# A change to a kernel

A Trainium2 kernel in raw Bass. Each change is traced through the code before it is run; then its result is given, and at the end why.

## The inputs

From the reference program:

~~~python
kernel_name = 'mk_flamingo_gated_d1_seqx_r8_f0e491'
~~~

The reference program's inputs, by name, type and shape:

~~~text
x: float32 [4, 256, 256]
ctx_512: float32 [4, 256, 64]
g_xattn: float32 [1]
g_ffn: float32 [1]
L0_xattn_q_norm_w: float32 [256]
L0_xattn_k_norm_w: float32 [64]
L0_xattn_w_out: float32 [256, 256]
L0_ffn_wq: float32 [256, 2048]
L0_ffn_bq: float32 [2048]
L0_ffn_wk: float32 [256, 2048]
L0_ffn_bk: float32 [2048]
L0_ffn_wv: float32 [256, 2048]
L0_ffn_bv: float32 [2048]
L0_ffn_wo: float32 [2048, 256]
L0_ffn_bo: float32 [256]
L0_ffn_ln1_w: float32 [256]
L0_ffn_ln1_b: float32 [256]
L0_ffn_ln2_w: float32 [256]
L0_ffn_ln2_b: float32 [256]
L0_ffn_w_gate: float32 [256, 4]
L0_ffn_we1: float32 [4, 256, 256]
L0_ffn_be1: float32 [4, 256]
L0_ffn_we2: float32 [4, 256, 256]
L0_ffn_be2: float32 [4, 256]
~~~

## The kernel

This version passes the check below. Parts that the changes do not touch are left out, as marked.

~~~python
from contextlib import ExitStack
import numpy as np
import concourse.bass as bass
from concourse import mybir
F32 = mybir.dt.float32
F32R = mybir.dt.float32r
BF16 = mybir.dt.bfloat16
I32 = mybir.dt.int32
ALU = mybir.AluOpType
ACT = mybir.ActivationFunctionType
AX = mybir.AxisListType
P = 128
B, S, D = 4, 256, 256
NT = B * S // P
KT = D // P
# ... lines 16 to 19 left out
H, HD = 16, 128
NP = H // 2
U = 2 * B
NU = NP * U
# ... lines 24 to 29 stand in the diff
C_ID, C_MASK, C_XCOS, C_XSIN, C_RCOSQ, C_RSINQ, C_RCOSK, C_RSINK, C_TIE = 0, 128, 384, 416, 448, 704, 960, 1216, 1472
C_END = 1488
# ... lines 32 to 38 stand in the diff
        def ps(name, shape=(P, 512), dt=F32):
            return stack.enter_context(nc.psum_tensor(name, list(shape), dt))
        def sem(name):
            return stack.enter_context(nc.semaphore(name))
        x_sb = sb("x_sb", [P, NT, D])
        ctx_sb = sb("ctx_sb", [P, NT, 64])
# ... lines 45 to 49 left out
        w_out_sb = sb("w_out_sb", [P, KT, D])
        w_gate_sb = sb("w_gate_sb", [P, KT, E])
        be2_sb = sb("be2_sb", [E, D])
        yacc = sb("yacc", [P, NT, D])
        hH = sb("hH", [P, KT, NT * P], F32R)
        hL = sb("hL", [P, KT, NT * P], F32R)
        mv = sb("mv", [P, NT, 2])
        bnst = sb("bnst", [P, NT, 6])
        small = sb("small", [P, 160])
# ... lines 59 to 66 left out
        woL = sb("woL", [P, 2, D], F32R)
# ... lines 68 to 71 left out
        QT = sb("QT", [P, 4, NT * P])
        V = sb("V", [P, NT, 256])
# ... lines 74 to 78 left out
        o_parts = sb("o_parts", [P, 2, 1024], F32R)
        oH = o_parts[:, 0, :].rearrange("p (m r n) -> p m r n", m=2, r=2)
# ... lines 81 to 86 stand in the diff
        we2L = weL[:, 2048:4096].rearrange("p (e n) -> p e n", e=NE)
        G = sb("G", [P, 2, 512])
# ... lines 89 to 91 left out
        combT = sb("combT", [E, NT, P])
        qn = sb("qn", [P, 2, D])
        kpack = V[:, :, :].rearrange("p t n -> p (t n)").bitcast(BF16).rearrange("p (n s d) -> p n s d", s=XS, d=XD)
        qpack = sb("qpack", [P, 2, 2, 8, XS, XD], BF16)
        kT = sb("kT", [P, B, XG, 256], BF16)
        qT = qk_room[:, :, :].rearrange("p a n -> p (a n)").bitcast(BF16).rearrange("p (x t h n) -> p x t h n", x=2, t=2, h=8)
# ... lines 98 to 106 stand in the diff
        rden = sb("rden", [P, 2, XH])
        WKC = sb("WKC", [P, 2, 64])
        WKS = sb("WKS", [P, 2, 64])
        kf = yacc[:, 0:2, :].rearrange("p t n -> p (t n)").rearrange("p (t n) -> p t n", t=NT)
        kf2 = yacc[:, 2:4, :].rearrange("p t n -> p (t n)").rearrange("p (t n) -> p t n", t=NT)
        kr = yacc[:, 4:6, :].rearrange("p t n -> p (t n)").rearrange("p (t n) -> p t n", t=NT)
        nh = sb("nh", [P, 2, D])
        hT = sm[:, :, :].rearrange("p a n -> p (a n)")[:, 0:512].rearrange("p (k n) -> p k n", k=KT)
        bank = [ps(f"bank{n}") for n in range(8)]
        S_B = bank[0:2]
        PT_B = bank[2:4]
        O_B = bank[4:6]
        M_B = bank[6:8]
        ident = cst_sb[:, C_ID:C_ID + P]
        ident_bf = bf_sb[:, 0:P]
        mask_bf = bf_sb[:, P:2 * P]
# ... lines 123 to 129 stand in the diff
        s = {n: sem(n) for n in names.split()}
        def wait(eng, name, value):
            eng.wait_ge(s[name], value)
        x_v = x.rearrange("b (t p) d -> p (b t) d", p=P)
        ctx_v = ctx_in.rearrange("b (t p) d -> p (b t) d", p=P)
# ... lines 135 to 138 left out
        M6, M7 = [("Q", 0, 0, 0), ("Q", 0, 0, 1)], [("K", b) for b in range(B)]
        for b in range(B):
            M6 += [("Q", b, 1, 0), ("Q", b, 1, 1)] + ([("OT", b - 1)] if b else [])
            M6 += [("Q", b + 1, 0, 0), ("Q", b + 1, 0, 1)] if b + 1 < B else []
            M7 += [("PJ", b), ("NT", b)]
        M6 += [("OT", B - 1)]
# ... lines 145 to 152 stand in the diff
                step(0, j)
            with eng.Fori(1, NP - peeled) as i:
                for j in range(U):
                    step(i, j)
            for i in range(NP - peeled, NP):
                for j in range(U):
                    step(i, j)
            for j in range(4):
                step(NP, j)
        def unit(i, j, lag):
            if not isinstance(i, int):
# ... lines 164 to 169 left out
        def pt_copy(eng, p):
            eng.wait_ge(s["pt_pe"], p + 1)
            if p >= 2:
                eng.wait_ge(s["pv_pe"], p - 1)
            copy = eng.tensor_copy if eng is nc.vector else eng.copy
            copy(PTs[:, p % 2, :], PT_B[p % 2][:, :]).then_inc(s[copier(p)[0]], 1)
        h2T = QT[:, 0:2, :]
        bank_bf = [bank[n][:, :].bitcast(BF16) for n in (6, 7)]
        block = stack.enter_context(nc.Block())
        @block.sync
        def _(sp):
            sp.dma_start(cst_sb[:, :], cst).then_inc(s["d_cst"], 16)
            sp.dma_start(ctx_sb[:, :, :], ctx_v).then_inc(s["d_ctx"], 16)
            sp.dma_start(rows_sb[:, :], rows.to_broadcast([P, R_END])).then_inc(s["d_rows"], 16)
            for b in range(B):
                sp.dma_start(x_sb[:, 2 * b:2 * b + 2, :], x_v[:, 2 * b:2 * b + 2, :]).then_inc(s[f"d_x{b}"], 16)
            sp.dma_start(cols_sb[:, :], cols).then_inc(s["d_cols"], 16)
# ... lines 187 to 197 stand in the diff
            sp.wait_ge(s["wo_ready"], 1)
            sp.dma_start(stgo[:, :, :], wo[1]).then_inc(s["d_wo"], 16)
            def swap(n, q):
                sp.wait_ge(s["chunk_f"], n + 1)
                sp.dma_start(qk_sw[0:64, q, :], qk_f[64:128, q, :]).then_inc(s[f"d_sw{q}"], 16)
                sp.dma_start(qk_sw[64:128, q, :], qk_f[0:64, q, :]).then_inc(s[f"d_sw{q}"], 16)
            for n in range(LEAD):
                swap(n, n % 2)
            def step(i, j):
                if unit(i, j, -LEAD):
                    swap(U * i + j + LEAD, j % 2)
            steps(sp, step)
            for b in range(B):
                sp.wait_ge(s["c_fin"], b + 1)
                sp.dma_start(out_v[:, 2 * b:2 * b + 2, :], yacc[:, 2 * b:2 * b + 2, :]).then_inc(s["d_out"], 16)
            sp.wait_ge(s["d_out"], 16 * B)
        @block.gpsimd
        def _(pool):
            seq = [0]
            def link(ins):
                seq[0] += 1
                ins.then_inc(s["pool_seq"], 1)
                pool.wait_ge(s["pool_seq"], seq[0])
# ... lines 221 to 242 left out
            def prep(b, X):
                if X == 0:
                    pool.wait_ge(s["qn_ready"], b + 1)
                if b:
                    pool.wait_ge(s["m6_pe"], m6["Q", b - 1, X, 1] + 1)
                qv = qn[:, :, X * P:(X + 1) * P]
                q4 = qv.rearrange("p t (h d) -> p t h d", d=XD)
                g4 = qf2[:, :].rearrange("p (t h d) -> p t h d", t=2, d=XD)
                w4 = WS[:, X, :, :].rearrange("p t (h d) -> p t h d", d=XD)
                pool.tensor_tensor(qf[:, :].rearrange("p (t n) -> p t n", t=2), qv, WC[:, X, :, :], ALU.mult)
                for t in range(2):
                    pool.tensor_tensor(g4[:, t, :, 0:8], q4[:, t, :, 8:16], w4[:, t, :, 0:8], ALU.mult)
                    last = pool.tensor_tensor(g4[:, t, :, 8:16], q4[:, t, :, 0:8], w4[:, t, :, 8:16], ALU.mult)
                link(last)
                link(pool.tensor_tensor(qf[:, :], qf[:, :], qf2[:, :], ALU.add))
                part = qpack[:, X, :, :, :, :].rearrange("p t h s d -> p (t h) s d")
                f = qf[:, :].rearrange("p (n d) -> p n d", d=XD)
                r = qr[:, :].rearrange("p (n d) -> p n d", d=XD)
                link(pool.tensor_copy(part[:, :, 0, :], f))
                link(pool.tensor_tensor(r, f, part[:, :, 0, :], ALU.subtract))
                link(pool.tensor_copy(part[:, :, 3, :], r))
                link(pool.tensor_tensor(r, r, part[:, :, 3, :], ALU.subtract))
                pool.tensor_copy(part[:, :, 6, :], r).then_inc(s["q_parts"], 1)
                pool.wait_ge(s["q_parts"], 2 * b + X + 1)
            def low_qk(c, p):
                r, k = divmod(c, 2)
                col = B_BQ + 16 * k + 2 * p + r
                pool.tensor_copy(qk_bias[:, c:c + 1], cols_sb[:, bass.ds(col, 1)]).then_inc(s["wqk_bias"], 1)
                pool.wait_ge(s["wqk_half"], 4 * p + c + 1)
                pool.tensor_tensor(wqkL[:, c], stg[:, k, :, r * HD:(r + 1) * HD], wqkH[:, c].bitcast(F32),
                                   ALU.subtract).then_inc(s["wqk_ready"], 1)
            def low_v(p):
                pool.wait_ge(s["wv_half"], p + 1)
                pool.tensor_tensor(wvL[:, :, :], stg[:, W_V, :, :], wvH[:, :, :].bitcast(F32), ALU.subtract).then_inc(s["wv_ready"], 1)
            def low_o(p):
                pool.wait_ge(s["wo_half"], p + 1)
                pool.tensor_tensor(woL[:, :, :], stgo[:, :, :], woH[:, :, :].bitcast(F32), ALU.subtract).then_inc(s["wo_ready"], 1)
            prep(0, 0)
            prep(0, 1)
            pool.wait_ge(s["d_ctx"], 16)
            for b in range(B):
# ... lines 284 to 289 stand in the diff
                r, k = divmod(c, 2)
                pool.tensor_copy(wqkH[:, c], stg[:, k, :, r * HD:(r + 1) * HD]).then_inc(s["wqk_half"], 1)
                low_qk(c, 0)
            pool.tensor_copy(wvH[:, :, :], stg[:, W_V, :, :]).then_inc(s["wv_half"], 1)
            low_v(0)
# ... lines 295 to 310 stand in the diff
                pool.tensor_tensor(y, y, rows_sb[:, R_BO:R_BO + D].unsqueeze(1).to_broadcast([P, 2, D]), ALU.add).then_inc(s["yacc_init"], 1)
                pool.wait_ge(s["hH_ready"], b + 1)
                cut = slice(256 * b, 256 * (b + 1))
                pool.tensor_tensor(hL[:, :, cut], hT[:, :, :], hH[:, :, cut].bitcast(F32), ALU.subtract).then_inc(s["h_ready"], 1)
            def rope_sin(sw_count, q, k):
                pool.wait_ge(s[f"d_sw{q}"], sw_count)
                col = C_RSINK if k else C_RSINQ
                v = qk_sw[:, q, :].rearrange("p (b t) -> p b t", b=2)
                pool.tensor_tensor(v, v, cst_sb[:, col:col + 256].unsqueeze(1).to_broadcast([P, 2, 256]), ALU.mult).then_inc(s["chunk_sw"], 1)
            for n in range(LEAD):
                rope_sin(32 * (n // 2 + 1), n % 2, n % 2)
            def step(i, j):
                more = not (isinstance(i, int) and i >= NP - 1)
                if unit(i, j, -LEAD):
                    rope_sin(32 * (4 * i + (j + LEAD) // 2 + 1), j % 2, j % 2)
                if more and j < 4:
                    low_qk(j, i + 1)
                if j == 3 and not (isinstance(i, int) and (i == 0 or i >= NP)):
# ... lines 329 to 334 stand in the diff
                cut = slice(256 * b, 256 * (b + 1))
                pool.tensor_tensor(hL[:, :, cut], h2T[:, :, cut], hH[:, :, cut].bitcast(F32), ALU.subtract).then_inc(s["c_h"], 1)
            for n in range(2 * NE):
                c, m = divmod(n, NE)
# ... lines 339 to 342 left out
                pool.tensor_copy(GH[:, (n // 2) % 2, n % 2, :], G[:, n % 2, :]).then_inc(s["c_gH"], 1)
        @block.scalar
        def _(act):
            act.wait_ge(s["d_ctx"], 16)
            for t in range(NT):
                ins = act.activation(kf2[:, t, :], ctx_sb[:, t, :], ACT.Square, accum_out=small[:, 8 + t:9 + t])
                ins.then_inc(s["ssk_done"], 1)
            act.wait_ge(s["d_rows"], 16)
            act.activation(small[:, 96:98], rows_sb[:, R_GX:R_GX + 2], ACT.Tanh).then_inc(s["tanh_done"], 1)
            def q_evac(b, X, t):
                n = m6["Q", b, X, t]
                act.wait_ge(s["m6_pe"], n + 1)
                act.activation(qT[:, X, t, :, :].rearrange("p h n -> p (h n)"), bank_bf[0][:, :], ACT.Copy).then_inc(s["m6_free"], 1)
            def o_evac(b):
                act.wait_ge(s["m6_pe"], m6["OT", b] + 1)
                act.activation(onT[:, :, :, :].rearrange("p k t n -> p (k t n)"), bank[6][:, :], ACT.Copy).then_inc(s["m6_free"], 1)
            def h_high(b):
                act.wait_ge(s["hT_ready"], b + 1)
                act.activation(hH[:, :, 256 * b:256 * (b + 1)], hT[:, :, :], ACT.Copy).then_inc(s["hH_ready"], 1)
            q_evac(0, 0, 0)
            q_evac(0, 0, 1)
            for p in range(NPX):
# ... lines 365 to 372 left out
                                         ACT.Exp, bias=nxm[:, p % 2, n:n + 1])
# ... lines 374 to 390 stand in the diff
                    act.wait_ge(s["rope_done"], n - 1)
# ... lines 392 to 397 stand in the diff
                q = j % 2
                more = not (isinstance(i, int) and i >= NP - 1)
# ... lines 400 to 408 left out
                if unit(i, j, -LEAD):
# ... lines 410 to 412 left out
                if unit(i, j, 1):
# ... lines 414 to 416 left out
                    act.activation(PTs[:, 1 - q, 0:384], bank[2][:, 0:384], ACT.Copy).then_inc(s["b_ptcopy"], 1)
                if unit(i, j, 2):
# ... lines 419 to 421 left out
                    act.activation(oH[:, ((j - 2) // 2) % 2, q, :], bank[3][:, 0:256], ACT.Copy).then_inc(s["b_oH"], 1)
                if more and j < 4:
# ... lines 424 to 426 left out
                    act.activation(wqkH[:, j], stg[:, k, :, r * HD:(r + 1) * HD], ACT.Copy).then_inc(s["wqk_half"], 1)
                if j == 3 and not (isinstance(i, int) and (i == 0 or i >= NP)):
                    act.wait_ge(s["d_wo"], 16 * (i + 1))
                    act.wait_ge(s["b_wo"], 4 * i)
                    act.activation(woH[:, :, :], stgo[:, :, :], ACT.Copy).then_inc(s["wo_half"], 1)
# ... lines 432 to 440 stand in the diff
                    act.dma_start(stg[:, :, :, :], wqkv[bass.ds(i + 2, 1)].rearrange("a p w k n -> (a p) w k n")).then_inc(s["d_wqkv"], 16)
            steps(act, step, 2)
            for b in range(B):
                act.wait_ge(s["c_hT"], b + 1)
                act.activation(hH[:, :, 256 * b:256 * (b + 1)], h2T[:, :, 256 * b:256 * (b + 1)], ACT.Copy).then_inc(s["c_hH"], 1)
# ... lines 446 to 449 left out
            for n in range(2 * NE):
                c, m = divmod(n, NE)
# ... lines 452 to 454 left out
                act.activation(G[:, n % 2, :], bank[n % 2][:, :], ACT.Gelu,
                               bias=cols_sb[:, B_BE1 + m:B_BE1 + m + 1]).then_inc(s["c_gelu"], 1)
        @block.vector
        def _(dve):
            seq = [0]
            def link(ins):
# ... lines 461 to 480 stand in the diff
            for t in range(NT):
                if t % 2 == 0:
                    dve.wait_ge(s[f"d_x{t // 2}"], 16)
                ins = dve.bn_stats(bnst[:, t, :], x_sb[:, t, :])
            link(ins)
            for t in range(NT):
                ins = dve.bn_aggr(mv[:, t, :], bnst[:, t, :])
            link(ins)
# ... lines 489 to 508 stand in the diff
                ins = dve.tensor_scalar(kr[:, t, :], ctx_sb[:, t, :], small[:, 40 + t:41 + t], XD ** -0.5, ALU.mult, ALU.mult)
# ... lines 510 to 519 left out
            link(dve.tensor_tensor(kf[:, :, :], kf[:, :, :], kf2[:, :, :], ALU.add))
# ... lines 521 to 539 left out
            for b in range(B):
                dve.wait_ge(s["m7_pe"], m7["K", b] + 1)
                dve.tensor_copy(kT[:, b, :, :].rearrange("p g n -> p (g n)"), bank_bf[1][:, :]).then_inc(s["m7_free"], 1)
            def norm_out(b):
# ... lines 544 to 548 left out
                for t in range(2):
                    o = O_B[t][:, 0:XH * VW].rearrange("p (h d) -> p h d", d=VW)
# ... lines 551 to 581 stand in the diff
                                            cols_sb[:, bias + k:bias + k + 1], ALU.mult, ALU.add)
                return ins
            def hidden_t(b):
                dve.wait_ge(s["m7_pe"], m7["NT", b] + 1)
                if b == 0:
                    dve.wait_ge(s["d_cols"], 16)
                else:
                    dve.wait_ge(s["h_ready"], b)
# ... lines 590 to 596 stand in the diff
                dve.wait_ge(s["s_pe"], p + 1)
                if p >= 2:
# ... lines 599 to 621 stand in the diff
                dve.tensor_tensor(QT[:, c, cols_].rearrange("p (b t) -> p b t", b=2), qk_f[:, q, :].rearrange("p (b t) -> p b t", b=2),
                                  cst_sb[:, col:col + 256].unsqueeze(1).to_broadcast([P, 2, 256]), ALU.mult).then_inc(s["chunk_cos"], 1)
            def rope_add(n, q, c, cols_):
                dve.wait_ge(s["chunk_sw"], n + 1)
                dve.wait_ge(s["chunk_cos"], n + 1)
                dve.tensor_tensor(QT[:, c, cols_], QT[:, c, cols_], qk_sw[:, q, :], ALU.add).then_inc(s["rope_done"], 1)
            def v_out(m, b, p):
                dve.wait_ge(s["v_pe"], m + 1)
# ... lines 630 to 643 stand in the diff
                q = j % 2
                if unit(i, j, 0):
# ... lines 646 to 648 left out
                    dve.memset(small[:, 111:112], 0.0)
                    dve.tensor_tensor_reduce(sm[:, q, 0:P], S_B[q][:, 0:P], cst_sb[:, C_MASK + P:C_MASK + 256], 1.0, 3e38,
                                             ALU.add, ALU.min, nm[:, q, 0:1])
                    dve.tensor_tensor_reduce(sm[:, q, P:3 * P], S_B[q][:, P:3 * P], cst_sb[:, C_MASK:C_MASK + 256], 1.0, 3e38,
                                             ALU.add, ALU.min, nm[:, q, 1:2]).then_inc(s["b_max"], 1)
                if unit(i, j, -4):
                    rope_add(T + 4, q, j % 4, groups[(j + 4) // 4 % 2])
# ... lines 656 to 658 left out
                if j % 2 == 1 and unit(i, j, 5):
# ... lines 660 to 663 left out
                    dve.tensor_tensor(y, y, bank[7][:, :], ALU.add).then_inc(s["b_yadd"], 1)
# ... lines 665 to 673 left out
                if unit(i, j, 2):
                    dve.wait_ge(s["b_oH"], T - 1)
                    h = oH[:, ((j - 2) // 2) % 2, q, :]
                    dve.tensor_tensor(oL[:, ((j - 2) // 2) % 2, q, :], bank[3][:, 0:256], h.bitcast(F32), ALU.subtract).then_inc(s["b_oL"], 1)
# ... lines 678 to 701 left out
            dve.tensor_tensor(V3(32), V3(0), Gt(96, 8).unsqueeze(2).to_broadcast([P, NT, E]), ALU.subtract).then_inc(s["c_gmax"], 1)
# ... lines 703 to 724 left out
            dve.tensor_tensor(Gt(392, 8), Gt(384, 8), Gt(376, 8), ALU.subtract).then_inc(s["c_gdiff"], 1)
# ... lines 726 to 731 left out
            dve.tensor_tensor(Gt(0, 32), Gt(120, 32), Gt(152, 32), ALU.add).then_inc(s["c_comb"], 1)
            dve.wait_ge(s["c_combT_pe"], 1)
            dve.tensor_copy(combT[:, 0:4, :].rearrange("p t n -> p (t n)"), bank[2][0:E, :])
            dve.tensor_copy(combT[:, 4:8, :].rearrange("p t n -> p (t n)"), bank[3][0:E, :]).then_inc(s["c_combT"], 1)
            for b in range(B):
                dve.wait_ge(s["c_be"], b + 1)
                y = yacc[:, 2 * b:2 * b + 2, :].rearrange("p t n -> p (t n)")
                dve.tensor_tensor(y, y, bank[6 + b % 2][:, :], ALU.add).then_inc(s["c_init"], 1)
            dve.wait_ge(s["c_init"], B)
            def low(n):
                dve.wait_ge(s["c_gH"], n + 1)
                dve.tensor_tensor(GL[:, (n // 2) % 2, n % 2, :], G[:, n % 2, :], GH[:, (n // 2) % 2, n % 2, :].bitcast(F32),
                                  ALU.subtract).then_inc(s["c_gL"], 1)
            def accumulate(m):
# ... lines 746 to 755 left out
                if e == E - 1:
                    dve.wait_ge(s["c_acc"], 2 * m + 2)
                    for b in range(2 * c, 2 * c + 2):
                        y = yacc[:, 2 * b:2 * b + 2, :].rearrange("p t n -> p (t n)")
                        xb = x_sb[:, 2 * b:2 * b + 2, :].rearrange("p t n -> p (t n)")
                        dve.scalar_tensor_tensor(y, y, small[:, 97:98], xb, ALU.mult, ALU.add).then_inc(s["c_fin"], 1)
# ... lines 762 to 767 left out
        def _(pe):
# ... lines 769 to 771 left out
            for b in range(B):
                if b:
                    pe.wait_ge(s["m7_free"], b)
# ... lines 775 to 778 left out
                ins.then_inc(s["m7_pe"], 1)
            def q_turn(b, X, t):
                n = m6["Q", b, X, t]
                pe.wait_ge(s["qpack_ready"], 2 * b + X + 1)
                if n:
                    pe.wait_ge(s["m6_free"], n)
# ... lines 785 to 787 left out
            def out_turn(b):
                n = m6["OT", b]
                pe.wait_ge(s["on_ready"], b + 1)
                pe.wait_ge(s["m6_free"], n)
                for k in range(KT):
                    for t in range(2):
                        ins = pe.transpose(bank[6][:, (2 * k + t) * P:(2 * k + t + 1) * P], on[:, t, k * P:(k + 1) * P], ident)
                ins.then_inc(s["m6_pe"], 1)
            def out_project(b):
                n = m7["PJ", b]
                pe.wait_ge(s["m6_free"], m6["OT", b] + 1)
                pe.wait_ge(s["m7_free"], n)
                if b == 0:
                    pe.wait_ge(s["d_wout"], 16)
                for t in range(2):
                    for k in range(KT):
                        ins = pe.matmul(bank[7][:, 256 * t:256 * (t + 1)], onT[:, k, t, :], w_out_sb[:, k, :], start=(k == 0), stop=(k == 1))
                ins.then_inc(s["m7_pe"], 1)
            def norm_turn(b):
                n = m7["NT", b]
                pe.wait_ge(s["nh_ready"], b + 1)
                pe.wait_ge(s["m7_free"], n)
                for k in range(KT):
                    for t in range(2):
                        ins = pe.transpose(bank[7][:, (2 * k + t) * P:(2 * k + t + 1) * P], nh[:, t, k * P:(k + 1) * P], ident)
                ins.then_inc(s["m7_pe"], 1)
            def x_scores(p):
# ... lines 815 to 817 left out
                pe.wait_ge(s["m6_free"], m6["Q", b, k // 6, 1] + 1)
                if p == 0:
                    pe.wait_ge(s["m7_free"], B)
# ... lines 821 to 826 left out
            def x_turn(p):
                pe.wait_ge(s["s_exp"], p + 1)
                if p >= 2:
                    pe.wait_ge(s[copier(p - 2)[0]], copier(p - 2)[1])
                for n in range(4):
                    ins = pe.transpose(PT_B[p % 2][:, n * P:(n + 1) * P], PR[:, p % 2, n * P:(n + 1) * P], ident)
                ins.then_inc(s["pt_pe"], 1)
            def x_values(p):
                b, k = divmod(p, XP)
                g, t, heads = piece(k)
                pe.wait_ge(s[copier(p)[0]], copier(p)[1])
                if p == 0:
                    pe.wait_ge(s["va_ready"], 1 + B)
                if k == 0 and b:
                    pe.wait_ge(s["on_ready"], b)
                for n, h in enumerate(heads):
                    for kt in range(t + 1):
                        ins = pe.matmul(O_B[t][:, h * VW:(h + 1) * VW], PTs[:, p % 2, (n * (t + 1) + kt) * P:(n * (t + 1) + kt + 1) * P],
                                        vA[:, 2 * b + kt, g, :], start=(kt == 0), stop=(kt == t))
# ... lines 846 to 872 stand in the diff
                for (aH, aL), (bH, bL) in pairs:
# ... lines 874 to 877 left out
            def project_qk(n, q, c, g, guard):
                if guard:
                    pe.wait_ge(s["chunk_f"], n - 1)
                cut = slice(512 * g, 512 * (g + 1))
                three(O_B[q][:, :], [((wqkH[:, c, k, :], wqkL[:, c, k, :]), (hH[:, k, cut], hL[:, k, cut])) for k in range(KT)]).then_inc(s["chunk_pe"], 1)
            def project_v(m, b, guard):
                if guard:
                    pe.wait_ge(s["v_ready"], m)
                for t in range(2):
# ... lines 887 to 902 stand in the diff
                if unit(i, j, 0):
# ... lines 904 to 907 left out
                    kt_ = QT[:, 2 * r + 1, 256 * b:256 * (b + 1)]
                    pe.matmul(S_B[q][:, 0:P], QT[:, 2 * r, 256 * b:256 * b + P], kt_[:, 0:P], start=True, stop=True)
                    pe.matmul(S_B[q][:, P:3 * P], QT[:, 2 * r, 256 * b + P:256 * (b + 1)], kt_, start=True, stop=True).then_inc(s["b_s"], 1)
                if unit(i, j, -LEAD):
                    if 2 <= j < 6:
                        pe.wait_ge(s["wqk_ready"], 4 * (i + 1) + j - 2 + 1)
                    c, g = chunk_at(j)
                    project_qk(T + LEAD, q, c, g, True)
# ... lines 916 to 922 left out
                if unit(i, j, 2):
# ... lines 924 to 930 left out
                    pe.matmul(bank[3][:, P:256], V[:, 2 * b + 1, r * HD:(r + 1) * HD], PTs[:, q, 256:384], start=False, stop=True).then_inc(s["b_pv"], 1)
                if v_event(i, j):
                    m = (j + 3) // 2
                    pe.wait_ge(s["wv_ready"], i + m // B + 1)
# ... lines 935 to 960 left out
            def middle(n):
# ... lines 962 to 966 left out
                cut = slice(512 * c, 512 * (c + 1))
                three(bank[n % 2][:, :], [((we1H[:, k, m * P:(m + 1) * P], we1L[:, k, m * P:(m + 1) * P]), (hH[:, k, cut], hL[:, k, cut])) for k in range(KT)]).then_inc(s["c_mid"], 1)
            def expert_out(m):
                c, e = divmod(m, E)
                pe.wait_ge(s["c_gL"], 2 * m + 2)
                for hf in range(2):
                    if m:
                        pe.wait_ge(s["c_acc"], 2 * (m - 1) + hf + 1)
                    for t in range(2):
                        cut = slice((2 * hf + t) * P, (2 * hf + t + 1) * P)
# ... lines 977 to 982 stand in the diff
            for n in range(NT):
                ins = pe.transpose(bank[2 + n // 4][0:E, (n % 4) * P:(n % 4 + 1) * P], gate[:, E * n:E * (n + 1)], ident)
            ins.then_inc(s["c_combT_pe"], 1)
            pe.wait_ge(s["c_combT"], 1)
            for b in range(B):
                if b >= 2:
                    pe.wait_ge(s["c_init"], b - 1)
                for t in range(2):
                    ins = pe.matmul(bank[6 + b % 2][:, 256 * t:256 * (t + 1)], combT[:, 2 * b + t, :], be2_sb[:, :], start=True, stop=True)
                ins.then_inc(s["c_be"], 1)
            pe.wait_ge(s["c_init"], B)
            for n in range(2, 2 * NE):
# ... lines 995 to 1021 left out
def kernel(**inputs):
# ... lines 1023 to 1026 left out
    def kxn(m, n):
        return m.reshape(n, P, *m.shape[1:]).swapaxes(0, 1)
    def col(v):
        return v.reshape(-1, P).T
    def pairs(m):
        return m.reshape(KT, P, NP, 256).transpose(2, 1, 0, 3)
    c = constants()
    arrays = {
        "x": a["x"],
        "ctx": a["ctx_512"],
        "cst": c,
        "cols": np.concatenate([col(w["bq"]), col(w["bk"]), col(w["ln1_w"]), col(w["ln1_b"]), col(w["ln2_w"]),
                                col(w["ln2_b"]), col(w["be1"])], 1),
        "rows": np.concatenate([a["L0_xattn_q_norm_w"], a["L0_xattn_k_norm_w"], w["bo"], a["g_xattn"], a["g_ffn"]])[None],
        "bv": w["bv"][None],
        "wqkv": np.stack([pairs(w["wq"]), pairs(w["wk"]), pairs(w["wv"])], 2),
        "wo": w["wo"].reshape(NP, 2, P, D).swapaxes(1, 2),
# ... lines 1044 to 1051 stand in the diff
    for name, v in arrays.items():
        args.append(nc.dram_tensor(name, v.shape, mybir.dt.from_np(v.dtype), kind="ExternalInput").ap())
    args.append(nc.dram_tensor("out_y", (B, S, D), F32, kind="ExternalOutput").ap())
    build_kernel(nc, *args)
    r = run_bass_kernel_spmd(nc, [arrays], core_ids=[0])
    return r.results[0]["out_y"]
~~~

## The check

Each version is built for the chip and then run in the instruction-level simulator with its race detector on. The run must end, and the outputs must be finite and agree with the reference within bounds. A version can fail by a data race, a semaphore race, a deadlock, NaN or inf, wrong values, a read of memory that it has not written, or a refusal by the build. The simulator fills memory that was never written with NaN and refuses most reads of bytes that still belong to an earlier tile.

## Change 1, to the kernel above

~~~diff
--- before.py
+++ after.py
@@ -24,6 +24,7 @@
 LEAD = 6
 E, I, IT = 4, 256, 2
 NE = E * IT
+WE_CUT = (KT * E * I + NE * D) // NP
 BIG = 1e30
 EPS = 1e-5
 RSQRT_SEED = 1597463007.0
@@ -32,7 +33,7 @@
 B_BQ, B_BK, B_L1W, B_L1B, B_L2W, B_L2B, B_BE1, B_END = 0, 16, 32, 34, 36, 38, 40, 48
 R_QW, R_KW, R_BO, R_GX, R_GF, R_END = 0, 256, 320, 576, 577, 578
 W_Q, W_K, W_V = 0, 1, 2
-def build_kernel(nc, x, ctx_in, cst, cols, rows, bv, wqkv, wo, w_out_t, w_gate, be2, we1, we2, out):
+def build_kernel(nc, x, ctx_in, cst, cols, rows, bv, wqkv, wo, w_out_t, w_gate, be2, we, out):
     with ExitStack() as stack:
         def sb(name, shape, dt=F32):
             return stack.enter_context(nc.sbuf_tensor(name, shape, dt))
@@ -81,6 +82,7 @@
         oL = o_parts[:, 1, :].rearrange("p (m r n) -> p m r n", m=2, r=2)
         weH = sb("weH", [P, 4096], F32R)
         weL = sb("weL", [P, 4096], F32R)
+        stge = sb("stge", [P, WE_CUT])
         we1H = weH[:, 0:2048].rearrange("p (k n) -> p k n", k=KT)
         we1L = weL[:, 0:2048].rearrange("p (k n) -> p k n", k=KT)
         we2H = weH[:, 2048:4096].rearrange("p (e n) -> p e n", e=NE)
@@ -98,9 +100,7 @@
         vA = sb("vA", [P, NT, XG, VW])
         WC = sb("WC", [P, 2, 2, P])
         WS = sb("WS", [P, 2, 2, P])
-        qf = sb("qf", [P, 256])
-        qf2 = sb("qf2", [P, 256])
-        qr = sb("qr", [P, 256])
+        qf, qf2, qr = G[:, 0, 0:256], G[:, 0, 256:512], G[:, 1, 0:256]
         on = sb("on", [P, 2, D])
         onT = sb("onT", [P, KT, 2, P])
         nxm = sb("nxm", [P, 2, 4])
@@ -123,7 +123,7 @@
         names = """d_x0 d_x1 d_x2 d_x3 d_ctx d_cst d_cols d_rows d_bv d_wout d_small d_wqkv d_wo d_we d_sw0 d_sw1 d_out
         bf_ready dve_seq pool_seq ssk_done wtab_ready va_ready qn_ready q_parts qpack_ready kpack_ready
         m6_pe m7_pe m6_free m7_free s_pe s_max s_exp pt_pe pt_copy_act pt_copy_dve pv_pe on_ready tanh_done
-        nh_ready yacc_init hT_ready hH_ready h_ready we_ready
+        nh_ready yacc_init hT_ready hH_ready h_ready we_half we_ready
         wqk_ready wqk_half wqk_bias wv_ready wv_half wo_ready wo_half b_recip c_gmax c_gexp c_gdiff chunk_pe chunk_f chunk_cos chunk_sw rope_done
         b_s b_max b_exp b_norm b_pt b_ptcopy b_pv b_oH b_oL b_wo b_yadd v_pe v_ready
         c_nh c_tr c_hT c_hH c_h c_logit c_comb c_combT_pe c_combT c_be c_init c_mid c_gelu c_gH c_gL c_exp_pe c_acc c_fin"""
@@ -145,8 +145,10 @@
         m6 = {e: n for n, e in enumerate(M6)}
         m7 = {e: n for n, e in enumerate(M7)}
         NPX = XP * B
+        def copied_by_act(p):
+            return p % 3 != 0
         def copier(p):
-            by_act = [n % 3 == 2 for n in range(p + 1)]
+            by_act = [copied_by_act(n) for n in range(p + 1)]
             return ("pt_copy_act", sum(by_act)) if by_act[p] else ("pt_copy_dve", p + 1 - sum(by_act))
         def steps(eng, step, peeled=1):
             for j in range(U):
@@ -187,11 +189,10 @@
             sp.dma_start(stg[:, :, :, :], wqkv[0]).then_inc(s["d_wqkv"], 16)
             sp.dma_start(stgo[:, :, :], wo[0]).then_inc(s["d_wo"], 16)
             sp.dma_start(w_out_sb[:, :, :], w_out_t).then_inc(s["d_wout"], 16)
+            sp.dma_start(stge[:, :], we[0]).then_inc(s["d_we"], 16)
             sp.dma_start(w_gate_sb[:, :, :], w_gate).then_inc(s["d_small"], 16)
             sp.dma_start(be2_sb[:, :], be2).then_inc(s["d_small"], 16)
             sp.dma_start(bv_sb[:, :], bv.to_broadcast([P, H * HD])).then_inc(s["d_bv"], 16)
-            sp.dma_start(QT[:, 0:2, :].rearrange("p c n -> p (c n)"), we1).then_inc(s["d_we"], 16)
-            sp.dma_start(QT[:, 2:4, :].rearrange("p c n -> p (c n)"), we2).then_inc(s["d_we"], 16)
             sp.wait_ge(s["wv_ready"], 1)
             sp.wait_ge(s["wqk_ready"], 4)
             sp.dma_start(stg[:, :, :, :], wqkv[1]).then_inc(s["d_wqkv"], 16)
@@ -284,6 +285,10 @@
                 pool.tensor_copy(vA[:, 2 * b:2 * b + 2, :, 0:XD].rearrange("p t g d -> p (t g) d"), ctx_sb[:, 2 * b:2 * b + 2, :].rearrange("p t (g d) -> p (t g) d", d=XD)).then_inc(s["va_ready"], 1)
             prep(1, 0)
             prep(1, 1)
+            prep(2, 0)
+            prep(2, 1)
+            prep(3, 0)
+            prep(3, 1)
             pool.wait_ge(s["d_wqkv"], 16)
             pool.wait_ge(s["d_cols"], 16)
             for c in range(4):
@@ -295,16 +300,6 @@
             pool.wait_ge(s["d_wo"], 16)
             pool.tensor_copy(woH[:, :, :], stgo[:, :, :]).then_inc(s["wo_half"], 1)
             low_o(0)
-            prep(2, 0)
-            prep(2, 1)
-            pool.wait_ge(s["d_we"], 32)
-            qt_flat = QT[:, :, :].rearrange("p c n -> p (c n)")
-            for a in range(0, 4096, 1024):
-                link(pool.tensor_copy(weH[:, a:a + 1024], qt_flat[:, a:a + 1024]))
-                pool.tensor_tensor(weL[:, a:a + 1024], qt_flat[:, a:a + 1024],
-                                   weH[:, a:a + 1024].bitcast(F32), ALU.subtract).then_inc(s["we_ready"], 1)
-            prep(3, 0)
-            prep(3, 1)
             for b in range(B):
                 pool.wait_ge(s["nh_ready"], b + 1)
                 y = yacc[:, 2 * b:2 * b + 2, :]
@@ -329,6 +324,10 @@
                     low_o(i)
                 if more and j == 4:
                     low_v(i + 1)
+                if j == 7 and not (isinstance(i, int) and i >= NP):
+                    pool.wait_ge(s["we_half"], i + 1)
+                    cut = bass.ds(WE_CUT * i, WE_CUT)
+                    pool.tensor_tensor(weL[:, cut], stge[:, :], weH[:, cut].bitcast(F32), ALU.subtract).then_inc(s["we_ready"], 1)
             steps(pool, step)
             for b in range(B):
                 pool.wait_ge(s["c_hH"], b + 1)
@@ -374,17 +373,19 @@
                 ins.then_inc(s["s_exp"], 1)
                 if k in (1, 2):
                     q_evac(b, 1, k - 1)
-                if k == 3 and b:
+                if k == 4 and b:
                     o_evac(b - 1)
                 if k in (7, 9) and b + 1 < B:
                     q_evac(b + 1, 0, (k - 7) // 2)
-                if k == 9 and b:
-                    h_high(b - 1)
-                if p >= 1 and (p - 1) % 3 == 2:
-                    pt_copy(act, p - 1)
-            pt_copy(act, NPX - 1)
+                if k == 2 and b >= 2:
+                    h_high(b - 2)
+                if p >= 2 and copied_by_act(p - 2):
+                    pt_copy(act, p - 2)
+            for p in range(NPX - 2, NPX):
+                if copied_by_act(p):
+                    pt_copy(act, p)
+            h_high(B - 2)
             o_evac(B - 1)
-            h_high(B - 1)
             def chunk_out(n, q, c, guard):
                 act.wait_ge(s["chunk_pe"], n + 1)
                 if guard:
@@ -392,6 +393,8 @@
                 act.activation(qk_f[:, q, :], O_B[q][:, :], ACT.Identity, bias=qk_bias[:, c:c + 1]).then_inc(s["chunk_f"], 1)
             act.wait_ge(s["wqk_bias"], 4)
             for n in range(LEAD):
+                if n == 4:
+                    h_high(B - 1)
                 chunk_out(n, n % 2, n % 4, n >= 2)
             def step(i, j):
                 T = U * i + j
@@ -432,9 +435,15 @@
                 if more and j == 4:
                     act.wait_ge(s["v_pe"], 4 * i + 4)
                     act.activation(wvH[:, :, :], stg[:, W_V, :, :], ACT.Copy).then_inc(s["wv_half"], 1)
+                if j == 0 and not (isinstance(i, int) and (i == 0 or i >= NP)):
+                    act.wait_ge(s["we_ready"], i)
+                    act.dma_start(stge[:, :], we[bass.ds(i, 1)].rearrange("a p n -> (a p) n")).then_inc(s["d_we"], 16)
                 if j == 5 and not (isinstance(i, int) and (i == 0 or i >= NP - 1)):
                     act.wait_ge(s["wo_ready"], i + 1)
                     act.dma_start(stgo[:, :, :], wo[bass.ds(i + 1, 1)].rearrange("a p w n -> (a p) w n")).then_inc(s["d_wo"], 16)
+                if j == 6 and not (isinstance(i, int) and i >= NP):
+                    act.wait_ge(s["d_we"], 16 * (i + 1))
+                    act.activation(weH[:, bass.ds(WE_CUT * i, WE_CUT)], stge[:, :], ACT.Copy).then_inc(s["we_half"], 1)
                 if j == 6 and not (isinstance(i, int) and i >= NP - 2):
                     act.wait_ge(s["wqk_ready"], 4 * (i + 2))
                     act.wait_ge(s["wv_ready"], i + 2)
@@ -461,20 +470,17 @@
                 seq[0] += 1
                 ins.then_inc(s["dve_seq"], 1)
                 dve.wait_ge(s["dve_seq"], seq[0])
-            def rsqrt(v, y, t):
+            def rsqrt_seed(v, y, t):
                 link(dve.tensor_scalar(t.bitcast(I32), v.bitcast(I32), 1, None, ALU.logical_shift_right))
                 link(dve.tensor_scalar(y.bitcast(I32), t.bitcast(I32), -1.0, RSQRT_SEED, ALU.mult, ALU.add))
+            def rsqrt_step(v, y, t):
+                link(dve.scalar_tensor_tensor(t, y, -0.5, y, ALU.mult, ALU.mult))
+                link(dve.tensor_tensor(t, t, v, ALU.mult))
+                link(dve.scalar_tensor_tensor(y, t, 1.5, y, ALU.add, ALU.mult))
+            def rsqrt(v, y, t):
+                rsqrt_seed(v, y, t)
                 for _ in range(3):
-                    link(dve.scalar_tensor_tensor(t, y, -0.5, y, ALU.mult, ALU.mult))
-                    link(dve.tensor_tensor(t, t, v, ALU.mult))
-                    link(dve.scalar_tensor_tensor(y, t, 1.5, y, ALU.add, ALU.mult))
-            def two_norms(var, n, r1, r2, a, t):
-                link(dve.tensor_scalar(a, var, EPS, None, ALU.add))
-                rsqrt(a, r1, t)
-                link(dve.tensor_tensor(a, var, r1, ALU.mult))
-                link(dve.tensor_tensor(a, a, r1, ALU.mult))
-                link(dve.tensor_scalar(a, a, EPS, None, ALU.add))
-                rsqrt(a, r2, t)
+                    rsqrt_step(v, y, t)
             dve.wait_ge(s["d_cst"], 16)
             dve.tensor_copy(ident_bf, ident)
             dve.tensor_scalar(mask_bf, cst_sb[:, C_MASK + P:C_MASK + 2 * P], -1.0, None, ALU.mult).then_inc(s["bf_ready"], 1)
@@ -489,20 +495,15 @@
             SM = lambda a, n: small[:, a:a + n]
             dve.wait_ge(s["ssk_done"], NT)
             link(dve.tensor_copy(SM(0, 8), mv[:, :, 1]))
-            link(dve.tensor_scalar(SM(8, 8), SM(8, 8), 1.0 / 64, None, ALU.mult))
-            link(dve.tensor_scalar(SM(16, 16), SM(0, 16), EPS, None, ALU.add))
+            dve.tensor_scalar(SM(16, 8), SM(0, 8), 1.0 + EPS, EPS * EPS, ALU.mult, ALU.add)
+            link(dve.tensor_scalar(SM(24, 8), SM(8, 8), 1.0 / 64, EPS, ALU.mult, ALU.add))
             rsqrt(SM(16, 16), SM(32, 16), SM(48, 16))
-            link(dve.tensor_tensor(SM(16, 8), SM(0, 8), SM(32, 8), ALU.mult))
-            link(dve.tensor_tensor(SM(16, 8), SM(16, 8), SM(32, 8), ALU.mult))
-            link(dve.tensor_scalar(SM(16, 8), SM(16, 8), EPS, None, ALU.add))
-            rsqrt(SM(16, 8), SM(64, 8), SM(48, 8))
-            link(dve.tensor_tensor(SM(72, 8), SM(32, 8), SM(64, 8), ALU.mult))
             def norm_q(b):
                 if b:
                     dve.wait_ge(s["q_parts"], 2 * b)
                 for t in range(2):
                     n = 2 * b + t
-                    ins = dve.tensor_scalar(qn[:, t, :], x_sb[:, n, :], mv[:, n, 0:1], small[:, 72 + n:73 + n], ALU.subtract, ALU.mult)
+                    ins = dve.tensor_scalar(qn[:, t, :], x_sb[:, n, :], mv[:, n, 0:1], small[:, 32 + n:33 + n], ALU.subtract, ALU.mult)
                 ins.then_inc(s["qn_ready"], 1)
             norm_q(0)
             for t in range(NT):
@@ -551,31 +552,39 @@
                     ins = dve.tensor_tensor(on[:, t, :].rearrange("p (h d) -> p h d", d=XD), o[:, :, 0:XD],
                                             rden[:, t, :].unsqueeze(2).to_broadcast([P, XH, XD]), ALU.mult)
                 ins.then_inc(s["on_ready"], 1)
-            def residual(b):
-                dve.wait_ge(s["m7_pe"], m7["PJ", b] + 1)
-                dve.wait_ge(s["tanh_done"], 1)
+            def residual(b, phase):
+                v, y, w = SM(112, 4), SM(116, 4), SM(120, 4)
                 xb = x_sb[:, 2 * b:2 * b + 2, :]
-                ins = dve.scalar_tensor_tensor(xb.rearrange("p t n -> p (t n)"), bank[7][:, :], small[:, 96:97],
-                                               xb.rearrange("p t n -> p (t n)"), ALU.mult, ALU.add)
-                ins.then_inc(s["m7_free"], 1)
-                dve.wait_ge(s["m7_free"], m7["PJ", b] + 1)
-                for t in range(2):
-                    ins = dve.bn_stats(bnst[:, t, :], x_sb[:, 2 * b + t, :])
-                link(ins)
-                for t in range(2):
-                    ins = dve.bn_aggr(mv[:, 2 * b + t, :], bnst[:, t, :])
-                link(ins)
-                link(dve.tensor_copy(SM(100, 2), mv[:, 2 * b:2 * b + 2, 1]))
-                two_norms(SM(100, 2), 2, SM(102, 2), SM(104, 2), SM(106, 2), SM(108, 2))
-                for t in range(2):
-                    n = 2 * b + t
-                    ins = dve.tensor_scalar(yacc[:, n, :], x_sb[:, n, :], mv[:, n, 0:1], small[:, 102 + t:103 + t], ALU.subtract, ALU.mult)
-                link(ins)
-                if b:
-                    dve.wait_ge(s["m7_pe"], m7["NT", b - 1] + 1)
-                for t in range(2):
-                    ins = dve.tensor_scalar(nh[:, t, :], yacc[:, 2 * b + t, :], small[:, 104 + t:105 + t], None, ALU.mult)
-                ins.then_inc(s["nh_ready"], 1)
+                if phase == 0:
+                    dve.wait_ge(s["m7_pe"], m7["PJ", b] + 1)
+                    dve.wait_ge(s["tanh_done"], 1)
+                    ins = dve.scalar_tensor_tensor(xb.rearrange("p t n -> p (t n)"), bank[7][:, :], small[:, 96:97],
+                                                   xb.rearrange("p t n -> p (t n)"), ALU.mult, ALU.add)
+                    ins.then_inc(s["m7_free"], 1)
+                if phase == 1:
+                    dve.wait_ge(s["m7_free"], m7["PJ", b] + 1)
+                    for t in range(2):
+                        ins = dve.bn_stats(bnst[:, t, :], x_sb[:, 2 * b + t, :])
+                    link(ins)
+                    for t in range(2):
+                        ins = dve.bn_aggr(mv[:, 2 * b + t, :], bnst[:, t, :])
+                    link(ins)
+                if phase == 2:
+                    dve.tensor_scalar(v[:, 0:2], mv[:, 2 * b:2 * b + 2, 1], EPS, None, ALU.add)
+                    link(dve.tensor_scalar(v[:, 2:4], mv[:, 2 * b:2 * b + 2, 1], 1.0 + EPS, EPS * EPS, ALU.mult, ALU.add))
+                    rsqrt_seed(v, y, w)
+                if 3 <= phase <= 5:
+                    rsqrt_step(v, y, w)
+                if phase == 5:
+                    for t in range(2):
+                        n = 2 * b + t
+                        ins = dve.tensor_scalar(yacc[:, n, :], x_sb[:, n, :], mv[:, n, 0:1], y[:, t:t + 1], ALU.subtract, ALU.mult)
+                    if b:
+                        dve.wait_ge(s["m7_pe"], m7["NT", b - 1] + 1)
+                    for t in range(2):
+                        n = 2 * b + t
+                        ins = dve.tensor_scalar(nh[:, t, :], x_sb[:, n, :], mv[:, n, 0:1], y[:, 2 + t:3 + t], ALU.subtract, ALU.mult)
+                    ins.then_inc(s["nh_ready"], 1)
             def affine(b, dst, bank_n, w, bias):
                 for k in range(KT):
                     ins = dve.tensor_scalar(dst[:, k, :], bank[bank_n][:, 256 * k:256 * (k + 1)], cols_sb[:, w + k:w + k + 1],
@@ -590,7 +599,7 @@
                 ins = affine(b, hT, 7, B_L1W, B_L1B)
                 ins.then_inc(s["m7_free"], 1)
                 dve.wait_ge(s["m7_free"], m7["NT", b] + 1)
-                dve.tensor_copy(small[:, 110:111], small[:, 109:110]).then_inc(s["hT_ready"], 1)
+                dve.memset(small[:, 110:111], 0.0).then_inc(s["hT_ready"], 1)
             for p in range(NPX):
                 b, k = divmod(p, XP)
                 g, t, heads = piece(k)
@@ -599,23 +608,25 @@
                     dve.wait_ge(s["s_exp"], p - 1)
                 dve.tensor_reduce(nxm[:, p % 2, 0:len(heads)], S_B[p % 2][:, :].rearrange("p (h n) -> p h n", h=len(heads)),
                                   AX.X, ALU.max, negate=True).then_inc(s["s_max"], 1)
-                if p >= 1 and (p - 1) % 3 != 2:
-                    pt_copy(dve, p - 1)
+                if p >= 2 and not copied_by_act(p - 2):
+                    pt_copy(dve, p - 2)
                 if k == 0 and b + 1 < B:
                     norm_q(b + 1)
-                if k == 2 and b:
+                if k == 1 and b >= 2:
+                    hidden_t(b - 2)
+                if k == 3 and b:
                     norm_out(b - 1)
-                if k == 4 and b + 1 < B:
+                if k == 5 and b + 1 < B:
                     pack(b + 1, 0)
-                if k == 6 and b:
-                    residual(b - 1)
-                if k == 8 and b + 1 < B:
+                if k >= 6 and b:
+                    residual(b - 1, k - 6)
+                if k == 10 and b + 1 < B:
                     pack(b + 1, 1)
-                if k == 9 and b:
-                    hidden_t(b - 1)
+            for p in range(NPX - 2, NPX):
+                if not copied_by_act(p):
+                    pt_copy(dve, p)
+            hidden_t(B - 2)
             norm_out(B - 1)
-            residual(B - 1)
-            hidden_t(B - 1)
             def rope_cos(n, q, c, cols_):
                 dve.wait_ge(s["chunk_f"], n + 1)
                 col = C_RCOSK if c % 2 else C_RCOSQ
@@ -630,14 +641,26 @@
                 bias = bv_sb[:, bass.ds(256 * p, 256)].unsqueeze(1).to_broadcast([P, 2, 256])
                 dve.tensor_tensor(V[:, 2 * b:2 * b + 2, :], bank[6][:, :].rearrange("p (t n) -> p t n", t=2), bias, ALU.add).then_inc(s["v_ready"], 1)
             groups = (slice(0, 512), slice(512, 1024))
-            dve.wait_ge(s["we_ready"], 4)
             dve.wait_ge(s["d_bv"], 16)
-            for n in range(LEAD):
-                rope_cos(n, n % 2, n % 4, groups[n // 4])
-                if n < 2:
-                    v_out(n, n, 0)
-                if 1 <= n <= 4:
-                    rope_add(n - 1, (n - 1) % 2, n - 1, groups[0])
+            residual(B - 1, 0)
+            residual(B - 1, 1)
+            rope_cos(0, 0, 0, groups[0])
+            residual(B - 1, 2)
+            rope_cos(1, 1, 1, groups[0])
+            rope_add(0, 0, 0, groups[0])
+            for phase in (3, 4, 5):
+                residual(B - 1, phase)
+            rope_add(1, 1, 1, groups[0])
+            v_out(0, 0, 0)
+            rope_cos(2, 0, 2, groups[0])
+            hidden_t(B - 1)
+            rope_add(2, 0, 2, groups[0])
+            rope_cos(3, 1, 3, groups[0])
+            v_out(1, 1, 0)
+            rope_add(3, 1, 3, groups[0])
+            for n in range(4, LEAD):
+                rope_cos(n, n % 2, n % 4, groups[1])
+            dve.wait_ge(s["h_ready"], B)
             dve.wait_ge(s["yacc_init"], B)
             def step(i, j):
                 T = U * i + j
@@ -846,27 +869,24 @@
                 ins.then_inc(s["pv_pe"], 1)
             q_turn(0, 0, 0)
             q_turn(0, 0, 1)
-            for p in range(NPX + 2):
+            for p in range(NPX + 3):
                 b, k = divmod(p, XP)
+                if k == 0 and b >= 2:
+                    norm_turn(b - 2)
                 if p < NPX:
                     x_scores(p)
                     if k in (1, 2):
                         q_turn(b, 1, k - 1)
-                    if k == 3 and b:
+                    if k == 4 and b:
                         out_turn(b - 1)
-                    if k == 5 and b:
+                    if k == 6 and b:
                         out_project(b - 1)
-                    if k == 9 and b:
-                        norm_turn(b - 1)
                     if k in (7, 9) and b + 1 < B:
                         q_turn(b + 1, 0, (k - 7) // 2)
-                if 1 <= p <= NPX:
-                    x_turn(p - 1)
-                if p >= 2:
-                    x_values(p - 2)
-            out_turn(B - 1)
-            out_project(B - 1)
-            norm_turn(B - 1)
+                if 2 <= p < NPX + 2:
+                    x_turn(p - 2)
+                if p >= 3:
+                    x_values(p - 3)
             def three(outp, pairs):
                 n = 3 * len(pairs)
                 m = 0
@@ -887,16 +907,23 @@
                     cut = slice((2 * b + t) * P, (2 * b + t + 1) * P)
                     ins = three(bank[6][:, 256 * t:256 * (t + 1)], [((hH[:, k, cut], hL[:, k, cut]), (wvH[:, k, :], wvL[:, k, :])) for k in range(KT)])
                 ins.then_inc(s["v_pe"], 1)
+            out_turn(B - 1)
+            pe.wait_ge(s["h_ready"], 2)
+            pe.wait_ge(s["wqk_ready"], 4)
+            project_qk(0, 0, 0, 0, False)
+            project_qk(1, 1, 1, 0, False)
+            out_project(B - 1)
+            pe.wait_ge(s["wv_ready"], 1)
+            pe.wait_ge(s["m6_free"], len(M6))
+            project_v(0, 0, False)
+            project_qk(2, 0, 2, 0, True)
+            norm_turn(B - 1)
+            project_v(1, 1, True)
+            project_qk(3, 1, 3, 0, True)
+            pe.wait_ge(s["m7_free"], len(M7))
             pe.wait_ge(s["h_ready"], B)
-            pe.wait_ge(s["m7_free"], len(M7))
-            pe.wait_ge(s["m6_free"], len(M6))
-            pe.wait_ge(s["on_ready"], B)
-            pe.wait_ge(s["wv_ready"], 1)
-            pe.wait_ge(s["wqk_ready"], 4)
-            for n in range(LEAD):
-                project_qk(n, n % 2, n % 4, n // 4, n >= 2)
-                if n < 2:
-                    project_v(n, n, n >= 1)
+            for n in range(4, LEAD):
+                project_qk(n, n % 2, n % 4, 1, True)
             def step(i, j):
                 T = U * i + j
                 q = j % 2
@@ -977,6 +1004,7 @@
                         ins = three(bank[6 + hf][:, 256 * t:256 * (t + 1)],
                                     [((GH[:, m % 2, k, cut], GL[:, m % 2, k, cut]), (we2H[:, 2 * e + k, :], we2L[:, 2 * e + k, :])) for k in range(IT)])
                     ins.then_inc(s["c_exp_pe"], 1)
+            pe.wait_ge(s["we_ready"], NP)
             middle(0)
             middle(1)
             pe.wait_ge(s["c_comb"], 1)
@@ -1044,8 +1072,8 @@
         "w_out_t": kxn(a["L0_xattn_w_out"].T, KT),
         "w_gate": kxn(w["w_gate"], KT),
         "be2": w["be2"],
-        "we1": kxn(w["we1"].transpose(1, 0, 2).reshape(D, E * I), KT).reshape(P, -1),
-        "we2": kxn(w["we2"].reshape(E * I, D), NE).reshape(P, -1),
+        "we": np.concatenate([kxn(w["we1"].transpose(1, 0, 2).reshape(D, E * I), KT).reshape(P, -1),
+                              kxn(w["we2"].reshape(E * I, D), NE).reshape(P, -1)], 1).reshape(P, NP, WE_CUT).swapaxes(0, 1),
     }
     nc = bacc.Bacc("TRN2", target_bir_lowering=False, num_devices=1)
     args, arrays = [], {f"in_{k}": np.ascontiguousarray(v) for k, v in arrays.items()}
~~~

### Trace

1. Hunks in order.
- WE_CUT added; `we1`, `we2` merge into `we`.
- `stge` added, [P, WE_CUT].
- qf, qf2, qr become views of G.
- Semaphore `we_half` added.
- `copied_by_act(p)` is `p % 3 != 0`; the copier counts follow.
- sp: `we[0]` goes to stge; the QT staging DMAs go.
- pool: prep(2) and prep(3) move before the weight work; the weH/weL block goes; weL is written per i at j == 7.
- act: out evacuation at k 4, h_high two batches late, copies two pieces late; h_high(B-1) sits before chunk 4; stge reload at j 0, weH cut at j 6.
- dve: rsqrt split into seed and step; both norms in one pass; `small` columns 32 and 112-123; residual in six phases; new tail mixing residual(3), rope_cos, rope_add, v_out, hidden_t(3).
- PE: turns and values one piece later, norm_turn(b-2) at k 0, new tail, a wait on we_ready NP.
- host: `we` packed.

2. Sizes. WE_CUT = (2·4·256 + 8·256)/8 = 512. The host array [P, 4096] becomes [8, P, 512], so `we[0]` fits stge. stge adds 2 KiB per partition and the removal of qf, qf2, qr frees 3 KiB. No space question remains.

3. Expert weights. Does reloading stge race? For i = 0, sp loads it (d_we 16). Act at j 6 waits `16 * (i + 1)`, writes weH and raises we_half; pool at j 7 waits `we_half >= i + 1`, reads stge and weH, and raises we_ready. Act at (1, 0) waits `we_ready >= 1` before the next DMA. Middle trip i = 4: the DMA waits 4, the copy waits 80. Last, i = 7: the copy waits 128 and we_ready reaches 8, which PE awaits before middle(0). The offset 512·i stays below 4096. Each reader precedes the overwriting DMA, so this holds.

4. Norm arithmetic. Two norms give 1/sqrt(var + eps(var + eps)), which is var·(1+eps) + eps², as in the new `tensor_scalar`. q now reads column 32+n, and k keeps 40+t. The lengths agree. Whether unseen lines use columns 112-123 or call `two_norms` cannot be told.

5. Cross pieces. XP is not printed; `k // 6` and phases `k - 6` up to 5 fit 12, hence NPX = 48. PE iteration p issues scores p, turn p-2, values p-3. Does turn p-2 wait on something later? It needs copier(p-4), which act or dve issues in its iteration p-2; that copy needs turn p-4 (PE iteration p-2) and values p-6 (PE iteration p-3). At p = 0 and 1 nothing is copied. In the middle, p = 27: x_values(24) waits `on_ready >= 2`, from norm_out(1) on dve in iteration 27 after the max of 27, whose scores PE has already issued. At the end, pieces 46 and 47 (46 % 3 = 1, 47 % 3 = 2) are copied by act after its loop, and PE runs to p = 50. No cycle appears in these printed waits; the act waits in the left-out lines are not judged.

6. Bank 7 order. M7 lists PJ0, NT0, PJ1, NT1, and so on. PE issues PJ0 at b 1 k 6, NT0 at b 2 k 0, PJ1 at b 2 k 6, NT2 at p = 48, then PJ3 and NT3. PJ1 waits m7_free 6, reached by hidden_t(0) at b 2 k 1. The turn numbers match.

7. h chain in the loop. hidden_t(1) on dve at b 3 k 1 waits `h_ready >= 1`. Pool produces it after prep(3,1), the weight halves and `nh_ready >= 1`. prep(3,1) needs m6_pe for Q(2,1,1), issued at b 2 k 2, and hH_ready 1 comes from h_high(0) on act at b 2 k 2. This advances.

8. PE tail. out_turn(3) waits `on_ready >= 4`, so O_B is free before project_qk(0). `h_ready >= 2` covers columns 0:512, since batches 0 and 1 hold 256 each. The value projection waits for all of m6_free before bank 6. Those early reads are covered.

9. dve tail, in printed order:
- `residual(B - 1, 0)` and `residual(B - 1, 1)`: need PJ3, which PE can issue.
- `rope_cos(0, 0, 0, groups[0])`: needs chunk_f 1, from act after project_qk(0).
- `residual(B - 1, 2)`, then `rope_cos(1, ...)`.
- `rope_add(0, 0, 0, groups[0])`: it begins `dve.wait_ge(s["chunk_sw"], n + 1)`, so chunk_sw >= 1.
- only then `for phase in (3, 4, 5): residual(B - 1, phase)`.

Who raises chunk_sw? The printed increment is in pool's rope_sin. Where does pool first call it? In `for n in range(LEAD): rope_sin(...)`, which follows the whole pool loop `for b in range(B)`. That loop opens with `pool.wait_ge(s["nh_ready"], b + 1)` and later holds `pool.wait_ge(s["hH_ready"], b + 1)`.

10. Values at that point. nh_ready is raised once per residual at phase 5: batches 0, 1, 2 at k 11 of b 1, 2, 3. When dve reaches rope_add(0), nh_ready is 3. Pool finishes b = 2 and at b = 3 waits for nh_ready 4. The fourth increment belongs to `residual(B - 1, 5)`, behind rope_add(0) in dve's own stream. chunk_sw is still 0, because rope_sin(0) lies behind pool's wait. Each waits for the other.

11. Can another path break it? sp's swap(0) waits only on chunk_f and its DMAs land, but they raise d_sw0, not chunk_sw. The diff moves prep and deletes the weight block, yet leaves rope_sin after the batch loop. Pool would also need hH_ready 4, thus hidden_t(3), which dve places after rope_add(0) and rope_add(1). In the old dve order residual(3) and hidden_t(3) both preceded every rope_add, so no such ring existed.

12. The others meanwhile: PE issues project_v(0) and project_qk(2), then stops in norm_turn(3) on `nh_ready >= 4`. Act's chunk_out(2) stops on rope_done 1. All are held by the same ring, on any timing.

13. Weighing. The weight reload, folded norms and piece pipeline trace cleanly where printed. Unseen uses of `small` or G are a minor doubt. The ring dve rope_add(0) → pool rope_sin(0) → nh_ready 4 → dve residual(3, 5) is certain on every schedule. The forecast is a hang at the end of the cross-attention part.

Verdict before the run: it deadlocks (chance of passing: 3 in 100).

### Result

The version deadlocked.

~~~text
DeadlockException: Deadlock detected!
simulate(): machine quiescent with 18 timeline(s) still parked — deadlock:
  core 0 I-2132: parked on SemWait { wait: SyncWait { sync_type: semaphore, id: 161, ant_name: Some("chunk_sw"), wait_mode: sem_ge_imm, wait_value: Some(1), wait_reg: None }, receive_overhead_ns: 11 }
  core 0 I-399: parked on SemWait { wait: SyncWait { sync_type: semaphore, id: 140, ant_name: Some("nh_ready"), wait_mode: sem_ge_imm, wait_value: Some(4), wait_reg: None }, receive_overhead_ns: 35 }
  core 0 I-4193: parked on SemWait { wait: SyncWait { sync_type: semaphore, id: 140, ant_name: Some("nh_ready"), wait_mode: sem_ge_imm, wait_value: Some(4), wait_reg: None }, receive_overhead_ns: 12 }
[cut]
~~~

## Trying a fix

Steps 9 to 11 found this ring: I-2132 matches the vector engine in `rope_add(0, ...)` on chunk_sw 1, and the two waits for nh_ready 4 match pool's batch loop (I-399) and `norm_turn(B - 1)` (I-4193). The list is cut. Pool must raise chunk_sw 2 before batch 3.

~~~diff
--- before.py
+++ after.py
@@ -301,5 +301,13 @@
             pool.tensor_copy(woH[:, :, :], stgo[:, :, :]).then_inc(s["wo_half"], 1)
             low_o(0)
-            for b in range(B):
+            def rope_sin(sw_count, q, k):
+                pool.wait_ge(s[f"d_sw{q}"], sw_count)
+                col = C_RSINK if k else C_RSINQ
+                v = qk_sw[:, q, :].rearrange("p (b t) -> p b t", b=2)
+                pool.tensor_tensor(v, v, cst_sb[:, col:col + 256].unsqueeze(1).to_broadcast([P, 2, 256]), ALU.mult).then_inc(s["chunk_sw"], 1)
+            for b in range(B):
+                if b == B - 1:
+                    for n in range(2):
+                        rope_sin(32, n, n)
                 pool.wait_ge(s["nh_ready"], b + 1)
                 y = yacc[:, 2 * b:2 * b + 2, :]
@@ -308,10 +316,5 @@
                 cut = slice(256 * b, 256 * (b + 1))
                 pool.tensor_tensor(hL[:, :, cut], hT[:, :, :], hH[:, :, cut].bitcast(F32), ALU.subtract).then_inc(s["h_ready"], 1)
-            def rope_sin(sw_count, q, k):
-                pool.wait_ge(s[f"d_sw{q}"], sw_count)
-                col = C_RSINK if k else C_RSINQ
-                v = qk_sw[:, q, :].rearrange("p (b t) -> p b t", b=2)
-                pool.tensor_tensor(v, v, cst_sb[:, col:col + 256].unsqueeze(1).to_broadcast([P, 2, 256]), ALU.mult).then_inc(s["chunk_sw"], 1)
-            for n in range(LEAD):
+            for n in range(2, LEAD):
                 rope_sin(32 * (n // 2 + 1), n % 2, n % 2)
             def step(i, j):
~~~

Chunks 0 and 1 need only `h_ready >= 2`, so pool can raise chunk_sw to 2 before it waits for nh_ready 4. Then rope_done 2 lets act pass `chunk_out(2)` and `chunk_out(3)` to `h_high(B - 1)`, and pool finishes batch 3 before chunk 2. The counts stay 32 per swap and six sine products in all. What remains is a fault in the new tail or the expert weights that the hang hid, likely in lines left out. Chance of passing: 82 in 100.

The patched version passed the check.

The run confirms that the ring is gone and that no second fault follows it in the simulator; no chip ran it. The change's interleaving stays; Pool's batch 3 work now queues behind two sine products. "Pool must raise chunk_sw 2 before batch 3" is too strict even with the DVE order kept: only `chunk_sw` 1 must precede the wait for `nh_ready` 4, and `chunk_sw` 2 need only precede pool's wait for `hH_ready` 4, since `rope_add(1, ...)` stands before `hidden_t(B - 1)` but after `residual(B - 1, 5)`. "need only `h_ready >= 2`" is false: `wqk_ready` 4 is awaited too. "six sine products in all" counts only those before the steps. The engines of the waits are inferred.

## Why change 1 failed

An increment that stands behind its own engine's unmet wait cannot release the engine it waits for; the rule comes from the code's stream order. Before the change, batch 3's norm and hidden work preceded every `rope_add`. A chip would hang too (not run): the big-picture page of the Trainium skill gives each engine its own stream, joined through semaphores, and the hang page names unsatisfiable waits as a cause.

The trace in hindsight. The forecast was right, and for the real cause. Steps 9 and 10 decided it: `chunk_sw` 0 against a wait for 1, and `nh_ready` 3 against a wait for 4. Step 12's stop of act on `rope_done` 1 is not in the printed part of the message. Step 5 inferred XP = 12 and left unprinted act waits open; step 4 left unseen uses of `small` open. The patched version keeps those lines, so its pass settles them for the simulator. The trace named no second fault.

To carry over. When one engine's tail is interleaved so that the consumer of a second engine's result moves ahead of work which that second engine awaits first, list both streams in issue order and check that no awaited increment stands behind a wait that only later work of the waiting engine can meet.
